# A change to a kernel

A Trainium2 kernel in Tile. Each change is traced through the code before it is run; then its result is given, and at the end why.

## The inputs

From the reference program:

~~~python
kernel_name = 'mk_adj_preln_d2_adj_512_5e125e'
~~~

The reference program's inputs, by name, type and shape:

~~~text
x: float32 [128, 128, 512]
adj: float32 [128, 128, 128]
L0_gnn_W1: float32 [1024, 512]
L0_gnn_b1: float32 [1024]
L0_gnn_gamma: float32 [1024]
L0_gnn_beta: float32 [1024]
L0_gnn_W2: float32 [512, 1024]
L0_gnn_b2: float32 [512]
L1_gnn_W: float32 [512, 1024]
~~~

## The kernel

This version passes the check below.

~~~python
from contextlib import ExitStack
import concourse.bass as bass
import concourse.tile as tile
from concourse import mybir
from concourse._compat import with_exitstack
FP = mybir.dt.float32
AF = mybir.ActivationFunctionType
ALU = mybir.AluOpType
AX = mybir.AxisListType
PSUM = bass.MemoryType.PSUM
DRAM = bass.MemoryType.DRAM
EPS_LN = 1e-5
EPS_DEG = 1e-6
TINY = 1.1754943508222875e-38
@with_exitstack
def gnn_kernel(
    ctx: ExitStack,
    tc: tile.TileContext,
    x: bass.AP,
    adj: bass.AP,
    w1t: bass.AP,
    b1: bass.AP,
    gamma: bass.AP,
    beta: bass.AP,
    w2t: bass.AP,
    b2: bass.AP,
    wt: bass.AP,
    out: bass.AP,
):
    nc = tc.nc
    N, C, D = x.shape
    DH = w1t.shape[1]
    P = 128
    KD, KH = D // P, DH // P
    assert C == P and D == 512 and DH == 2 * D
    const = ctx.enter_context(tc.tile_pool(name="const", bufs=1))
    pool = ctx.enter_context(tc.tile_pool(name="pool", bufs=2))
    dram = ctx.enter_context(tc.tile_pool(name="dram", bufs=3, space=DRAM))
    psum = ctx.enter_context(tc.tile_pool(name="psum", bufs=7, space=PSUM))
    psmall = ctx.enter_context(tc.tile_pool(name="psmall", bufs=1, space=PSUM))
    def bank(name):
        return psum.tile([P, 512], FP, tag="ps", name=name)
    X, ADJ, ADJB = {}, {}, {}
    B = 32
    Q = P // B
    def load_blocks(dst, src):
        for j in range(Q):
            nc.sync.dma_start(
                out=dst[B * j : B * (j + 1), :].rearrange("b (i a) -> b i a", a=B),
                in_=src.rearrange("(i b) (j a) -> j b i a", b=B, a=B)[j],
            )
    def spread_blocks(dst, src, width, tag):
        K = width // P
        t = pool.tile([P, width], FP, tag=tag + "bt", name="bt")
        nc.vector.transpose(t, src)
        d = dram.tile([P, width], FP, tag=tag + "d", name="scratch")
        nc.sync.dma_start(out=d, in_=t)
        for jj in range(Q):
            for i in range(Q):
                nc.sync.dma_start(
                    out=dst[B * jj : B * (jj + 1), :, B * i : B * (i + 1)],
                    in_=d[B * i : B * (i + 1)].rearrange("a (j k b) -> j a k b", j=Q, k=K)[jj],
                )
    def load(b):
        X[b] = pool.tile([P, D], FP, tag="x", name="x_t", bufs=5)
        ADJ[b] = pool.tile([P, P], FP, tag="adj", name="adj_t", bufs=4)
        ADJB[b] = pool.tile([P, P], FP, tag="adjb", name="adjb", bufs=4)
        nc.sync.dma_start(out=ADJ[b], in_=adj[b])
        load_blocks(ADJB[b], adj[b])
        nc.sync.dma_start(out=X[b], in_=x[b])
    w1 = const.tile([P, KD, DH], FP, name="w1")
    w2 = const.tile([P, KH, D], FP, name="w2")
    w3 = const.tile([P, 2 * KD, D], FP, name="w3")
    b1_bc = const.tile([P, DH], FP, name="b1_bc")
    b2_bc = const.tile([P, D], FP, name="b2_bc")
    gb = const.tile([P, 2, KH], FP, name="gb")
    nc.scalar.dma_start(out=w1, in_=w1t.rearrange("(k p) h -> p k h", p=P))
    nc.scalar.dma_start(out=b1_bc, in_=b1.partition_broadcast(P))
    for jj in range(Q):
        part = slice(B * jj, B * (jj + 1))
        for i, v in enumerate((gamma, beta)):
            src = v.rearrange("(l a) (j h) -> j a h l", a=B, j=Q)[jj]
            for h in range(2):
                nc.gpsimd.dma_start(out=gb[part, i, 4 * h : 4 * h + 4], in_=src[:, h, :])
        nc.gpsimd.dma_start(out=w2[part], in_=w2t.rearrange("(j k a) o -> j a k o", j=Q, a=B)[jj])
    nc.gpsimd.dma_start(out=b2_bc, in_=b2.partition_broadcast(P))
    for jj in range(Q):
        nc.gpsimd.dma_start(out=w3[B * jj : B * (jj + 1), :KD, :],
                            in_=wt[:D].rearrange("(j k a) o -> j a k o", j=Q, a=B)[jj])
    nc.gpsimd.dma_start(out=w3[:, KD:, :], in_=wt[D:].rearrange("(k p) o -> p k o", p=P))
    eps = const.tile([P, 1], FP, name="eps")
    nc.vector.memset(eps, EPS_LN)
    betas = const.tile([P, KH, P], FP, name="betas")
    c0 = const.tile([P, D], FP, name="c0")
    def prepare_w2():
        nc.vector.tensor_copy(betas, gb[:, 1, :].unsqueeze(2).to_broadcast([P, KH, P]))
        pc = bank("pc")
        for k in range(KH):
            nc.tensor.matmul(pc, betas[:, k, :], w2[:, k, :], start=(k == 0), stop=(k == KH - 1))
        nc.vector.tensor_copy(c0, pc)
        for k in range(KH):
            nc.vector.tensor_scalar(w2[:, k, :], w2[:, k, :], gb[:, 0, k : k + 1], None, ALU.mult)
    def ln_stats(src, width, tag):
        st = pool.tile([P, width // 512, 6], FP, tag=tag + "st", name="st")
        for i in range(width // 512):
            nc.vector.bn_stats(st[:, i, :], src[:, i * 512 : (i + 1) * 512])
        mv = pool.tile([P, 2], FP, tag=tag + "mv", name="mv", bufs=3)
        nc.vector.bn_aggr(mv, st.rearrange("p i s -> p (i s)"))
        sd = pool.tile([P, 1], FP, tag=tag + "sd", name="sd", bufs=3)
        nc.scalar.activation(sd, mv[:, 1:2], AF.Sqrt, bias=eps)
        return mv, sd
    def ln_scale(mv, sd, tag):
        rs = pool.tile([P, 2], FP, tag=tag + "rs", name="rs", bufs=3)
        nc.vector.reciprocal(rs[:, 0:1], sd)
        nc.vector.scalar_tensor_tensor(rs[:, 1:2], mv[:, 0:1], -1.0, rs[:, 0:1], ALU.mult, ALU.mult)
        return rs
    def ln_relu(dst, src, mv, sd, tag):
        rs = ln_scale(mv, sd, tag)
        nc.scalar.activation(dst, src, AF.Relu, bias=rs[:, 1:2], scale=rs[:, 0:1])
    ST1, ST2, ST3 = {}, {}, {}
    HT, ANB, ANT, SB, S, DN = ({} for _ in range(6))
    H0, XB, Z1, R, NT, G, X1, H3, H3T, AGT = ({} for _ in range(10))
    def stats_and_incidence(b):
        ST1[b] = ln_stats(X[b], D, "l1")
        a = ADJ.pop(b)
        deg = pool.tile([P, 1], FP, tag="deg", name="deg")
        nc.vector.tensor_reduce(deg, a, AX.X, ALU.add)
        rdeg = pool.tile([P, 1], FP, tag="rdeg", name="rdeg")
        nc.vector.tensor_scalar(rdeg, deg, EPS_DEG, None, ALU.max)
        nc.vector.reciprocal(rdeg, rdeg)
        an = pool.tile([P, P], FP, tag="an", name="an")
        nc.vector.tensor_scalar(an, a, rdeg, None, ALU.mult)
        d = dram.tile([P, P], FP, tag="and", name="an_scratch")
        nc.sync.dma_start(out=d, in_=an)
        ANB[b] = pool.tile([P, P], FP, tag="anb", name="anb")
        load_blocks(ANB[b], d)
        at = pool.tile([P, P], FP, tag="adjt", name="adjt")
        nc.vector.transpose(at, ADJB.pop(b))
        HT[b] = pool.tile([P, P], FP, tag="ht", name="ht", bufs=3)
        cnt = pool.tile([P, 1], FP, tag="cnt", name="cnt")
        nc.vector.tensor_scalar(HT[b], at, 0.0, None, ALU.not_equal, ALU.add, accum_out=cnt)
        be = pool.tile([P, 1], FP, tag="be", name="be")
        nc.vector.tensor_scalar(be, cnt, 1.0, None, ALU.max)
        nc.vector.reciprocal(be, be)
        SB[b] = pool.tile([P, P + 1], FP, tag="sb", name="sb", bufs=3)
        nc.vector.tensor_scalar(SB[b][:, :P], HT[b], be, None, ALU.mult)
        nc.vector.tensor_copy(SB[b][:, P : P + 1], at[:, 0:1])
    def norm_and_transposes(b):
        H0[b] = pool.tile([P, D], FP, tag="h0", name="h0", bufs=4)
        ln_relu(H0[b], X[b], *ST1.pop(b), "l1")
        ANT[b] = pool.tile([P, P], FP, tag="ant", name="ant", bufs=13)
        nc.vector.transpose(ANT[b], ANB.pop(b))
        XB[b] = pool.tile([P, D], FP, tag="xb", name="xb", bufs=11)
        nc.gpsimd.tensor_tensor(XB[b], X.pop(b), H0[b], ALU.add)
    def node_matrix(b):
        ps = psmall.tile([P, P + 1], FP, tag="ps_s", name="ps_s")
        nc.tensor.matmul(ps, HT.pop(b), SB.pop(b), start=True, stop=True)
        S[b] = pool.tile([P, P], FP, tag="s", name="s", bufs=11)
        nc.scalar.activation(S[b], ps[:, :P], AF.Copy)
        dn = pool.tile([P, 1], FP, tag="dn", name="dn")
        nc.vector.tensor_copy(dn, ps[:, P : P + 1])
        inv = pool.tile([P, 1], FP, tag="inv", name="inv")
        nc.vector.tensor_scalar(inv, dn, TINY, None, ALU.max)
        nc.vector.reciprocal(inv, inv)
        DN[b] = pool.tile([P, 1], FP, tag="dinv", name="dinv", bufs=11)
        nc.vector.scalar_tensor_tensor(DN[b], dn, 0.0, inv, ALU.is_gt, ALU.mult)
    def conv1_nodes(b):
        pz = bank("pz1")
        h = H0.pop(b)
        for k in range(KD):
            nc.tensor.matmul(pz[:, k * P : (k + 1) * P], h[:, k * P : (k + 1) * P], S[b],
                             start=True, stop=True)
        Z1[b] = pool.tile([P, KD, P], FP, tag="z1", name="z1")
        nc.scalar.activation(Z1[b].rearrange("p k c -> p (k c)"), pz, AF.Copy)
    def conv1_weights(b):
        z = Z1.pop(b)
        R[b] = pool.tile([P, DH], FP, tag="r", name="r", bufs=4)
        for j in range(DH // 512):
            cols = slice(j * 512, (j + 1) * 512)
            po = bank("po1")
            for k in range(KD):
                nc.tensor.matmul(po, z[:, k, :], w1[:, k, cols], start=(k == 0), stop=(k == KD - 1))
            nc.vector.scalar_tensor_tensor(R[b][:, cols], po, DN[b], b1_bc[:, cols], ALU.mult, ALU.add)
        nc.scalar.activation(R[b], R[b], AF.Relu)
    def inner_stats(b):
        ST2[b] = ln_stats(R[b], DH, "l2")
    def inner_norm(b):
        mv, sd = ST2.pop(b)
        rs = pool.tile([P, 1], FP, tag="l2rs", name="l2rs")
        nc.vector.reciprocal(rs, sd)
        nc.vector.tensor_scalar(R[b], R[b], mv[:, 0:1], rs, ALU.subtract, ALU.mult)
    def inner_transposes(b):
        NT[b] = pool.tile([P, KH, P], FP, tag="nt", name="nt", bufs=3)
        spread_blocks(NT[b], R.pop(b), DH, "n")
    def conv2_weights(b):
        n = NT.pop(b)
        pg = bank("pg")
        for k in range(KH):
            nc.tensor.matmul(pg, n[:, k, :], w2[:, k, :], start=(k == 0), stop=(k == KH - 1))
        G[b] = pool.tile([P, D], FP, tag="g", name="g")
        nc.vector.tensor_tensor(G[b], pg, c0, ALU.add)
        nc.gpsimd.tensor_tensor(XB[b], XB[b], b2_bc, ALU.add)
    def conv2_nodes(b):
        py = bank("py")
        nc.tensor.matmul(py, S.pop(b), G.pop(b), start=True, stop=True)
        X1[b] = pool.tile([P, D], FP, tag="x1", name="x1", bufs=5)
        nc.vector.scalar_tensor_tensor(X1[b], py, DN.pop(b), XB.pop(b), ALU.mult, ALU.add)
        ST3[b] = ln_stats(X1[b], D, "l3")
    def norm_layer1(b):
        H3[b] = pool.tile([P, D], FP, tag="h3", name="h3", bufs=3)
        ln_relu(H3[b], X1[b], *ST3.pop(b), "l3")
        H3T[b] = pool.tile([P, KD, P], FP, tag="h3t", name="h3t", bufs=4)
        spread_blocks(H3T[b], H3[b], D, "h")
    def aggregate(b):
        h, an = H3.pop(b), ANT.pop(b)
        pa = bank("pag")
        for k in range(KD):
            nc.tensor.matmul(pa[:, k * P : (k + 1) * P], h[:, k * P : (k + 1) * P], an,
                             start=True, stop=True)
        AGT[b] = pool.tile([P, KD, P], FP, tag="agt", name="agt")
        nc.scalar.activation(AGT[b].rearrange("p k c -> p (k c)"), pa, AF.Copy)
    def finish(b):
        h, g = H3T.pop(b), AGT.pop(b)
        po = bank("po2")
        for k in range(2 * KD):
            lhs = h[:, k, :] if k < KD else g[:, k - KD, :]
            nc.tensor.matmul(po, lhs, w3[:, k, :], start=(k == 0), stop=(k == 2 * KD - 1))
        o = pool.tile([P, D], FP, tag="o", name="o", bufs=3)
        nc.vector.scalar_tensor_tensor(o, po, 0.0, X1.pop(b), ALU.max, ALU.add)
        nc.sync.dma_start(out=out[b], in_=o)
    ahead = 2
    stages = [
        (0, load),
        (ahead, stats_and_incidence),
        (ahead + 1, norm_and_transposes),
        (ahead + 2, node_matrix),
        (ahead + 3, conv1_nodes),
        (ahead + 4, conv1_weights),
        (ahead + 5, inner_stats),
        (ahead + 6, inner_norm),
        (ahead + 7, inner_transposes),
        (ahead + 9, conv2_weights),
        (ahead + 10, conv2_nodes),
        (ahead + 11, norm_layer1),
        (ahead + 12, aggregate),
        (ahead + 13, finish),
    ]
    for t in range(N + stages[-1][0]):
        if t == ahead + 5:
            prepare_w2()
        if t < N:
            load(t)
        for lag, stage in reversed(stages[1:]):
            if 0 <= t - lag < N:
                stage(t - lag)
_OUT = ((128, 128, 512), "float32")
def kernel(x, adj, L0_gnn_W1, L0_gnn_b1, L0_gnn_gamma, L0_gnn_beta, L0_gnn_W2, L0_gnn_b2, L1_gnn_W):
    import numpy as np
    import concourse.bacc as bacc
    from concourse.bass_utils import run_bass_kernel_spmd
    given = {
        "x": np.asarray(x),
        "adj": np.asarray(adj),
        "w1t": np.asarray(L0_gnn_W1).T,
        "b1": np.asarray(L0_gnn_b1),
        "gamma": np.asarray(L0_gnn_gamma).reshape(-1, 128).T,
        "beta": np.asarray(L0_gnn_beta).reshape(-1, 128).T,
        "w2t": np.asarray(L0_gnn_W2).T,
        "b2": np.asarray(L0_gnn_b2),
        "wt": np.asarray(L1_gnn_W).T,
    }
    nc = bacc.Bacc("TRN2", target_bir_lowering=False, num_devices=1)
    arrays, args = {}, []
    for name, a in given.items():
        a = np.ascontiguousarray(a)
        arrays[f"in_{name}_dram"] = a
        args.append(nc.dram_tensor(f"in_{name}_dram", a.shape, mybir.dt.from_np(a.dtype), kind="ExternalInput").ap())
    shape, dtype = _OUT
    args.append(nc.dram_tensor("out_dram", shape, mybir.dt.from_np(np.dtype(dtype)), kind="ExternalOutput").ap())
    with tile.TileContext(nc) as tc:
        gnn_kernel(tc, *args)
    r = run_bass_kernel_spmd(nc, [arrays], core_ids=[0])
    return r.results[0]["out_dram"]
~~~

## The check

Each version is built for the chip and then run in the instruction-level simulator with its race detector on. The run must end, and the outputs must be finite and agree with the reference within bounds. A version can fail by a data race, a semaphore race, a deadlock, NaN or inf, wrong values, a read of memory that it has not written, or a refusal by the build. The simulator fills memory that was never written with NaN and refuses most reads of bytes that still belong to an earlier tile. Tile gives a tile its slot at its first write; tiles of one tag take their slots in the order in which the code first writes them, while other ready work may be reordered; a deadlock over slots is found when the kernel is built. The race detector takes semaphore waits and drains, with what follows from them, as order. Queue order serves between TensorE's matmuls and transposes, except in the row-tile case below; on another engine it does not order a compute instruction's write after an earlier compute instruction's read, whatever the distance. It also counts as data races, when nothing orders them, two engines on one PSUM bank and 32-partition quadrant, reads included; two matmuls from different row tiles of one tiling mode into one bank and quadrant; and two Pool instructions in which different Q7 cores both read or both write the same 16 partitions, the cores being counted from each operand's start partition. A wait on an engine's compute instruction covers its earlier compute instructions. Most reads of SBUF or PSUM bytes last written under another tensor's name are refused, padding included.

## Change 1, to the kernel above

~~~diff
--- before.py
+++ after.py
@@ -4,6 +4,7 @@
 from concourse import mybir
 from concourse._compat import with_exitstack
 FP = mybir.dt.float32
+FR = mybir.dt.float32r
 AF = mybir.ActivationFunctionType
 ALU = mybir.AluOpType
 AX = mybir.AxisListType
@@ -12,6 +13,8 @@
 EPS_LN = 1e-5
 EPS_DEG = 1e-6
 TINY = 1.1754943508222875e-38
+DOWN = 1.0 - 2.0**-13
+ONE_UP = 1.0 + 2.0**-12
 @with_exitstack
 def gnn_kernel(
     ctx: ExitStack,
@@ -31,228 +34,427 @@
     N, C, D = x.shape
     DH = w1t.shape[1]
     P = 128
+    B = 32
+    Q = P // B
     KD, KH = D // P, DH // P
     assert C == P and D == 512 and DH == 2 * D
+    ADD, SUB, MUL, MAX, AND = ALU.add, ALU.subtract, ALU.mult, ALU.max, ALU.bitwise_and
+    copy = nc.scalar.activation
     const = ctx.enter_context(tc.tile_pool(name="const", bufs=1))
-    pool = ctx.enter_context(tc.tile_pool(name="pool", bufs=2))
+    pool = ctx.enter_context(tc.tile_pool(name="pool", bufs=1))
     dram = ctx.enter_context(tc.tile_pool(name="dram", bufs=3, space=DRAM))
-    psum = ctx.enter_context(tc.tile_pool(name="psum", bufs=7, space=PSUM))
-    psmall = ctx.enter_context(tc.tile_pool(name="psmall", bufs=1, space=PSUM))
+    psum = ctx.enter_context(tc.tile_pool(name="psum", bufs=6, space=PSUM))
     def bank(name):
-        return psum.tile([P, 512], FP, tag="ps", name=name)
-    X, ADJ, ADJB = {}, {}, {}
-    B = 32
-    Q = P // B
+        return psum.tile([P, 512], FP, tag="w", name=name)
+    def small_bank(name):
+        return psum.tile([P, 512], FP, tag="n", name=name, bufs=2)
+    b1_bc = const.tile([P, DH], FP, name="b1_bc")
+    b2_bc = const.tile([P, D], FP, name="b2_bc")
+    c0 = const.tile([P, D], FP, name="c0")
+    gb = const.tile([P, 2, KH], FP, name="gb")
+    eps = const.tile([P, 1], FP, name="eps")
+    nc.vector.memset(eps, EPS_LN)
+    def parts(tag, k, n):
+        return {m: const.tile([P, k, n], FP, name=tag + m) for m in "hld"}
+    w1, w2, w3 = parts("w1", KD, DH), parts("w2", KH, D), parts("w3", KD, DH)
+    RAW = {}
+    def raw(key, tag, chunks):
+        RAW[key] = t = pool.tile([P, chunks, 512], FP, tag=tag, name="raw")
+        return t
+    def split_weight(w, key, ks, cols, eng):
+        h, l, d = (w[m][:, ks, cols].bitcast(FR) for m in "hld")
+        a = RAW.pop(key)
+        copy(h, a, AF.Copy, scale=DOWN)
+        eng.tensor_tensor(l, a, h, SUB)
+        copy(l, l, AF.Copy, scale=4096.0)
+        eng.tensor_tensor(d, l, h, SUB)
+    HALVES = slice(0, 512), slice(512, 1024)
+    PAIRS = tuple(slice(k, k + 2) for k in range(0, KH, 2))
+    def load_w1():
+        src = w1t.rearrange("(k p) h -> p k h", p=P)
+        for half in range(2):
+            for i in range(2):
+                t = raw((1, half, i), ("r", "t1", "t2", "t3")[2 * half + i], 2)
+                nc.scalar.dma_start(out=t, in_=src[:, PAIRS[i], HALVES[half]])
+    def split_w1():
+        for half in range(2):
+            for i in range(2):
+                split_weight(w1, (1, half, i), PAIRS[i], HALVES[half],
+                             (nc.vector, nc.gpsimd)[half * i])
+    W2_TILES = ((0, 2, "t1"), (2, 2, "t2"), (4, 2, "t3"), (6, 1, "h1"), (7, 1, "h2"))
+    def load_w2():
+        src = w2t.rearrange("(j k a) o -> j a k o", j=Q, a=B)
+        for k, n, tag in W2_TILES:
+            t = raw((2, k), tag, n)
+            for j in range(Q):
+                nc.sync.dma_start(out=t[B * j : B * (j + 1)], in_=src[j, :, k : k + n])
+    def scale_w2():
+        for k, n, _ in W2_TILES:
+            for i in range(n):
+                t = RAW[2, k][:, i, :]
+                copy(t, t, AF.Copy, scale=vector_of(1, k + i))
+    def split_w2():
+        for k, n, _ in W2_TILES:
+            split_weight(w2, (2, k), slice(k, k + n), slice(0, D), nc.vector)
+    ROUNDS = tuple(tuple((c // KD, c % KD) for c in range(3 * i, min(3 * i + 3, 2 * KD)))
+                   for i in range(3))
+    def load_w3(i):
+        src = wt.rearrange("(n j k a) o -> n j a k o", n=2, j=Q, a=B)
+        for (half, k), tag in zip(ROUNDS[i], ("h1", "h2", "h3")):
+            t = raw((3, half, k), tag, 1)
+            for j in range(Q):
+                nc.sync.dma_start(out=t[B * j : B * (j + 1), 0], in_=src[1 - half, j, :, k])
+    def split_w3(i):
+        for half, k in ROUNDS[i]:
+            split_weight(w3, (3, half, k), slice(k, k + 1), HALVES[half], nc.gpsimd)
+    def load_small():
+        for dst, src in ((b1_bc, b1), (b2_bc, b2)):
+            nc.sync.dma_start(out=dst, in_=src.partition_broadcast(P))
+        for j in range(Q):
+            for i, v in enumerate((beta, gamma)):
+                nc.sync.dma_start(
+                    out=gb[B * j : B * (j + 1), i].rearrange("a (l m) -> a l m", m=2),
+                    in_=v.rearrange("(l a) (j m) -> j a l m", a=B, j=Q)[j])
+    def vector_of(i, k):
+        c = 2 * (k % 4) + k // 4
+        return gb[:, i, c : c + 1]
+    def chunk_of_w2(k):
+        return RAW[2, k][:, 0, :] if k > 5 else RAW[2, k - k % 2][:, k % 2, :]
+    def beta_row():
+        acc = pool.tile([P, D], FP, tag="A", name="acc")
+        ones = pool.tile([P, P], FP, tag="ant", name="ones", bufs=4)
+        nc.gpsimd.memset(ones, 1.0)
+        part = pool.tile([P, D], FP, tag="B", name="part")
+        for k in range(KH):
+            t = part if k else acc
+            nc.gpsimd.tensor_scalar(t, chunk_of_w2(k), vector_of(0, k), None, MUL)
+            if k:
+                nc.gpsimd.tensor_tensor(acc, acc, part, ADD)
+        pc = small_bank("pc")
+        nc.tensor.matmul(pc, ones, acc, start=True, stop=True)
+        nc.vector.tensor_copy(c0, pc)
+    X, ADJ, ADJB, ANT = {}, {}, {}, {}
     def load_blocks(dst, src):
         for j in range(Q):
             nc.sync.dma_start(
-                out=dst[B * j : B * (j + 1), :].rearrange("b (i a) -> b i a", a=B),
+                out=dst[B * j : B * (j + 1)].rearrange("b (i a) -> b i a", a=B),
                 in_=src.rearrange("(i b) (j a) -> j b i a", b=B, a=B)[j],
             )
-    def spread_blocks(dst, src, width, tag):
-        K = width // P
-        t = pool.tile([P, width], FP, tag=tag + "bt", name="bt")
-        nc.vector.transpose(t, src)
-        d = dram.tile([P, width], FP, tag=tag + "d", name="scratch")
-        nc.sync.dma_start(out=d, in_=t)
-        for jj in range(Q):
-            for i in range(Q):
-                nc.sync.dma_start(
-                    out=dst[B * jj : B * (jj + 1), :, B * i : B * (i + 1)],
-                    in_=d[B * i : B * (i + 1)].rearrange("a (j k b) -> j a k b", j=Q, k=K)[jj],
-                )
-    def load(b):
-        X[b] = pool.tile([P, D], FP, tag="x", name="x_t", bufs=5)
-        ADJ[b] = pool.tile([P, P], FP, tag="adj", name="adj_t", bufs=4)
-        ADJB[b] = pool.tile([P, P], FP, tag="adjb", name="adjb", bufs=4)
-        nc.sync.dma_start(out=ADJ[b], in_=adj[b])
-        load_blocks(ADJB[b], adj[b])
-        nc.sync.dma_start(out=X[b], in_=x[b])
-    w1 = const.tile([P, KD, DH], FP, name="w1")
-    w2 = const.tile([P, KH, D], FP, name="w2")
-    w3 = const.tile([P, 2 * KD, D], FP, name="w3")
-    b1_bc = const.tile([P, DH], FP, name="b1_bc")
-    b2_bc = const.tile([P, D], FP, name="b2_bc")
-    gb = const.tile([P, 2, KH], FP, name="gb")
-    nc.scalar.dma_start(out=w1, in_=w1t.rearrange("(k p) h -> p k h", p=P))
-    nc.scalar.dma_start(out=b1_bc, in_=b1.partition_broadcast(P))
-    for jj in range(Q):
-        part = slice(B * jj, B * (jj + 1))
-        for i, v in enumerate((gamma, beta)):
-            src = v.rearrange("(l a) (j h) -> j a h l", a=B, j=Q)[jj]
-            for h in range(2):
-                nc.gpsimd.dma_start(out=gb[part, i, 4 * h : 4 * h + 4], in_=src[:, h, :])
-        nc.gpsimd.dma_start(out=w2[part], in_=w2t.rearrange("(j k a) o -> j a k o", j=Q, a=B)[jj])
-    nc.gpsimd.dma_start(out=b2_bc, in_=b2.partition_broadcast(P))
-    for jj in range(Q):
-        nc.gpsimd.dma_start(out=w3[B * jj : B * (jj + 1), :KD, :],
-                            in_=wt[:D].rearrange("(j k a) o -> j a k o", j=Q, a=B)[jj])
-    nc.gpsimd.dma_start(out=w3[:, KD:, :], in_=wt[D:].rearrange("(k p) o -> p k o", p=P))
-    eps = const.tile([P, 1], FP, name="eps")
-    nc.vector.memset(eps, EPS_LN)
-    betas = const.tile([P, KH, P], FP, name="betas")
-    c0 = const.tile([P, D], FP, name="c0")
-    def prepare_w2():
-        nc.vector.tensor_copy(betas, gb[:, 1, :].unsqueeze(2).to_broadcast([P, KH, P]))
-        pc = bank("pc")
-        for k in range(KH):
-            nc.tensor.matmul(pc, betas[:, k, :], w2[:, k, :], start=(k == 0), stop=(k == KH - 1))
-        nc.vector.tensor_copy(c0, pc)
-        for k in range(KH):
-            nc.vector.tensor_scalar(w2[:, k, :], w2[:, k, :], gb[:, 0, k : k + 1], None, ALU.mult)
-    def ln_stats(src, width, tag):
-        st = pool.tile([P, width // 512, 6], FP, tag=tag + "st", name="st")
-        for i in range(width // 512):
-            nc.vector.bn_stats(st[:, i, :], src[:, i * 512 : (i + 1) * 512])
-        mv = pool.tile([P, 2], FP, tag=tag + "mv", name="mv", bufs=3)
-        nc.vector.bn_aggr(mv, st.rearrange("p i s -> p (i s)"))
-        sd = pool.tile([P, 1], FP, tag=tag + "sd", name="sd", bufs=3)
-        nc.scalar.activation(sd, mv[:, 1:2], AF.Sqrt, bias=eps)
-        return mv, sd
-    def ln_scale(mv, sd, tag):
-        rs = pool.tile([P, 2], FP, tag=tag + "rs", name="rs", bufs=3)
-        nc.vector.reciprocal(rs[:, 0:1], sd)
-        nc.vector.scalar_tensor_tensor(rs[:, 1:2], mv[:, 0:1], -1.0, rs[:, 0:1], ALU.mult, ALU.mult)
-        return rs
-    def ln_relu(dst, src, mv, sd, tag):
-        rs = ln_scale(mv, sd, tag)
-        nc.scalar.activation(dst, src, AF.Relu, bias=rs[:, 1:2], scale=rs[:, 0:1])
-    ST1, ST2, ST3 = {}, {}, {}
-    HT, ANB, ANT, SB, S, DN = ({} for _ in range(6))
-    H0, XB, Z1, R, NT, G, X1, H3, H3T, AGT = ({} for _ in range(10))
-    def stats_and_incidence(b):
-        ST1[b] = ln_stats(X[b], D, "l1")
-        a = ADJ.pop(b)
-        deg = pool.tile([P, 1], FP, tag="deg", name="deg")
-        nc.vector.tensor_reduce(deg, a, AX.X, ALU.add)
-        rdeg = pool.tile([P, 1], FP, tag="rdeg", name="rdeg")
-        nc.vector.tensor_scalar(rdeg, deg, EPS_DEG, None, ALU.max)
-        nc.vector.reciprocal(rdeg, rdeg)
-        an = pool.tile([P, P], FP, tag="an", name="an")
-        nc.vector.tensor_scalar(an, a, rdeg, None, ALU.mult)
-        d = dram.tile([P, P], FP, tag="and", name="an_scratch")
-        nc.sync.dma_start(out=d, in_=an)
-        ANB[b] = pool.tile([P, P], FP, tag="anb", name="anb")
-        load_blocks(ANB[b], d)
-        at = pool.tile([P, P], FP, tag="adjt", name="adjt")
-        nc.vector.transpose(at, ADJB.pop(b))
-        HT[b] = pool.tile([P, P], FP, tag="ht", name="ht", bufs=3)
-        cnt = pool.tile([P, 1], FP, tag="cnt", name="cnt")
-        nc.vector.tensor_scalar(HT[b], at, 0.0, None, ALU.not_equal, ALU.add, accum_out=cnt)
-        be = pool.tile([P, 1], FP, tag="be", name="be")
-        nc.vector.tensor_scalar(be, cnt, 1.0, None, ALU.max)
-        nc.vector.reciprocal(be, be)
-        SB[b] = pool.tile([P, P + 1], FP, tag="sb", name="sb", bufs=3)
-        nc.vector.tensor_scalar(SB[b][:, :P], HT[b], be, None, ALU.mult)
-        nc.vector.tensor_copy(SB[b][:, P : P + 1], at[:, 0:1])
-    def norm_and_transposes(b):
-        H0[b] = pool.tile([P, D], FP, tag="h0", name="h0", bufs=4)
-        ln_relu(H0[b], X[b], *ST1.pop(b), "l1")
-        ANT[b] = pool.tile([P, P], FP, tag="ant", name="ant", bufs=13)
-        nc.vector.transpose(ANT[b], ANB.pop(b))
-        XB[b] = pool.tile([P, D], FP, tag="xb", name="xb", bufs=11)
-        nc.gpsimd.tensor_tensor(XB[b], X.pop(b), H0[b], ALU.add)
-    def node_matrix(b):
-        ps = psmall.tile([P, P + 1], FP, tag="ps_s", name="ps_s")
-        nc.tensor.matmul(ps, HT.pop(b), SB.pop(b), start=True, stop=True)
-        S[b] = pool.tile([P, P], FP, tag="s", name="s", bufs=11)
-        nc.scalar.activation(S[b], ps[:, :P], AF.Copy)
-        dn = pool.tile([P, 1], FP, tag="dn", name="dn")
-        nc.vector.tensor_copy(dn, ps[:, P : P + 1])
-        inv = pool.tile([P, 1], FP, tag="inv", name="inv")
-        nc.vector.tensor_scalar(inv, dn, TINY, None, ALU.max)
+    def load_x(g):
+        X[g] = pool.tile([P, D], FP, tag="x", name="x_t", bufs=6)
+        nc.sync.dma_start(out=X[g], in_=x[g])
+    def load_adj(g):
+        ADJ[g] = pool.tile([P, P], FP, tag="adj", name="adj_t")
+        nc.sync.dma_start(out=ADJ[g], in_=adj[g])
+    def load_adjb(g):
+        ADJB[g] = pool.tile([P, P], FP, tag="adjb", name="adjb", bufs=2)
+        load_blocks(ADJB[g], adj[g])
+    NM, SD, RS = {}, {}, {}
+    def centre(key, sums, width):
+        NM[key] = nm = pool.tile([P, 1], FP, tag=f"nm{key[0]}", name="nm", bufs=2)
+        copy(nm, sums, AF.Copy, scale=-1.0 / width)
+    def spread(key, src, junk, width):
+        ss = pool.tile([P, 1], FP, tag=f"ss{key[0]}", name="ss", bufs=2)
+        copy(junk, src, AF.Square, bias=NM[key], accum_out=ss)
+        SD[key] = sd = pool.tile([P, 1], FP, tag=f"sd{key[0]}", name="sd", bufs=2)
+        copy(sd, ss, AF.Sqrt, bias=eps, scale=1.0 / width)
+    def sums(key, src, junk, width, func=AF.Identity):
+        sm = pool.tile([P, 1], FP, tag=f"sm{key[0]}", name="sm", bufs=2)
+        copy(junk, src, func, accum_out=sm)
+        centre(key, sm, width)
+    def scales(g, kind):
+        key = kind, g
+        RS[key] = rs = pool.tile([P, 2], FP, tag=f"rs{kind}", name="rs", bufs=2)
+        nc.vector.reciprocal(rs[:, 0:1], SD.pop(key))
+        nc.vector.tensor_tensor(rs[:, 1:2], NM.pop(key), rs[:, 0:1], MUL)
+    def normalise(key, dst, src, func):
+        rs = RS.pop(key)
+        copy(dst, src, func, bias=rs[:, 1:2], scale=rs[:, 0:1])
+    SB, HT, S, DN, H0, Z, PZ = ({} for _ in range(7))
+    def mean_operator(g):
+        a = ADJ.pop(g)
+        deg = pool.tile([P, 1], FP, tag="deg", name="deg", bufs=2)
+        nc.vector.tensor_reduce(deg, a, AX.X, ADD)
+        nc.vector.tensor_scalar(deg, deg, EPS_DEG, None, MAX)
+        nc.vector.reciprocal(deg, deg)
+        nc.vector.tensor_scalar(a, a, deg, None, MUL)
+        ADJ[g] = a
+    def mean_out(g):
+        ANT[g] = trip_out(ADJ.pop(g), "an")
+    def mean_in(g):
+        d = ANT[g]
+        ANT[g] = pool.tile([P, P], FP, tag="anb", name="anb")
+        load_blocks(ANT[g], d)
+    def mean_transpose(g):
+        anb = ANT[g]
+        ANT[g] = pool.tile([P, P], FP, tag="ant", name="ant", bufs=4)
+        nc.vector.transpose(ANT[g], anb)
+    def incidence(g):
+        HT[g] = at = pool.tile([P, P], FP, tag="ht", name="adjt")
+        nc.vector.transpose(at, ADJB.pop(g))
+        SB[g] = sb = pool.tile([P, P + 1], FP, tag="sb", name="sb")
+        nc.vector.tensor_copy(sb[:, P : P + 1], at[:, 0:1])
+        nc.vector.tensor_scalar(at, at, 0.0, None, ALU.not_equal)
+        cnt = pool.tile([P, 1], FP, tag="cnt", name="cnt", bufs=2)
+        nc.vector.tensor_reduce(cnt, at, AX.X, ADD)
+        nc.vector.tensor_scalar(cnt, cnt, 1.0, None, MAX)
+        nc.vector.reciprocal(cnt, cnt)
+        nc.vector.tensor_scalar(sb[:, :P], at, cnt, None, MUL)
+    def node_matrix(g):
+        ps = small_bank("ps_s")
+        nc.tensor.matmul(ps[:, : P + 1], HT.pop(g), SB.pop(g), start=True, stop=True)
+        S[g] = pool.tile([P, P], FP, tag="s", name="s", bufs=4)
+        copy(S[g], ps[:, :P], AF.Copy)
+        inv = pool.tile([P, 1], FP, tag="inv", name="inv", bufs=2)
+        w = ps[:, P : P + 1]
+        nc.vector.tensor_scalar(inv, w, TINY, None, MAX)
         nc.vector.reciprocal(inv, inv)
-        DN[b] = pool.tile([P, 1], FP, tag="dinv", name="dinv", bufs=11)
-        nc.vector.scalar_tensor_tensor(DN[b], dn, 0.0, inv, ALU.is_gt, ALU.mult)
-    def conv1_nodes(b):
-        pz = bank("pz1")
-        h = H0.pop(b)
+        DN[g] = dn = pool.tile([P, 2], FP, tag="dinv", name="dinv", bufs=6)
+        nc.vector.scalar_tensor_tensor(dn[:, 0:1], w, 0.0, inv, ALU.is_gt, MUL)
+        nc.vector.tensor_scalar(dn[:, 1:2], dn[:, 0:1], ONE_UP, None, MUL)
+    def x_sums(g):
+        H0[g] = pool.tile([P, D], FP, tag="B", name="h0")
+        sums((1, g), X[g], H0[g], D)
+        spread((1, g), X[g], H0[g], D)
+    def x_norm(g):
+        normalise((1, g), H0[g], X[g], AF.Relu)
+    def residual(g):
+        nc.gpsimd.tensor_tensor(X[g], X[g], H0[g], ADD)
+        nc.gpsimd.tensor_tensor(X[g], X[g], b2_bc, ADD)
+    def conv1_nodes(g):
+        PZ[g] = z = small_bank("pz")
         for k in range(KD):
-            nc.tensor.matmul(pz[:, k * P : (k + 1) * P], h[:, k * P : (k + 1) * P], S[b],
+            nc.tensor.matmul(z[:, k * P : (k + 1) * P], H0[g][:, k * P : (k + 1) * P], S[g],
                              start=True, stop=True)
-        Z1[b] = pool.tile([P, KD, P], FP, tag="z1", name="z1")
-        nc.scalar.activation(Z1[b].rearrange("p k c -> p (k c)"), pz, AF.Copy)
-    def conv1_weights(b):
-        z = Z1.pop(b)
-        R[b] = pool.tile([P, DH], FP, tag="r", name="r", bufs=4)
-        for j in range(DH // 512):
-            cols = slice(j * 512, (j + 1) * 512)
-            po = bank("po1")
-            for k in range(KD):
-                nc.tensor.matmul(po, z[:, k, :], w1[:, k, cols], start=(k == 0), stop=(k == KD - 1))
-            nc.vector.scalar_tensor_tensor(R[b][:, cols], po, DN[b], b1_bc[:, cols], ALU.mult, ALU.add)
-        nc.scalar.activation(R[b], R[b], AF.Relu)
-    def inner_stats(b):
-        ST2[b] = ln_stats(R[b], DH, "l2")
-    def inner_norm(b):
-        mv, sd = ST2.pop(b)
-        rs = pool.tile([P, 1], FP, tag="l2rs", name="l2rs")
-        nc.vector.reciprocal(rs, sd)
-        nc.vector.tensor_scalar(R[b], R[b], mv[:, 0:1], rs, ALU.subtract, ALU.mult)
-    def inner_transposes(b):
-        NT[b] = pool.tile([P, KH, P], FP, tag="nt", name="nt", bufs=3)
-        spread_blocks(NT[b], R.pop(b), DH, "n")
-    def conv2_weights(b):
-        n = NT.pop(b)
-        pg = bank("pg")
-        for k in range(KH):
-            nc.tensor.matmul(pg, n[:, k, :], w2[:, k, :], start=(k == 0), stop=(k == KH - 1))
-        G[b] = pool.tile([P, D], FP, tag="g", name="g")
-        nc.vector.tensor_tensor(G[b], pg, c0, ALU.add)
-        nc.gpsimd.tensor_tensor(XB[b], XB[b], b2_bc, ALU.add)
-    def conv2_nodes(b):
-        py = bank("py")
-        nc.tensor.matmul(py, S.pop(b), G.pop(b), start=True, stop=True)
-        X1[b] = pool.tile([P, D], FP, tag="x1", name="x1", bufs=5)
-        nc.vector.scalar_tensor_tensor(X1[b], py, DN.pop(b), XB.pop(b), ALU.mult, ALU.add)
-        ST3[b] = ln_stats(X1[b], D, "l3")
-    def norm_layer1(b):
-        H3[b] = pool.tile([P, D], FP, tag="h3", name="h3", bufs=3)
-        ln_relu(H3[b], X1[b], *ST3.pop(b), "l3")
-        H3T[b] = pool.tile([P, KD, P], FP, tag="h3t", name="h3t", bufs=4)
-        spread_blocks(H3T[b], H3[b], D, "h")
-    def aggregate(b):
-        h, an = H3.pop(b), ANT.pop(b)
-        pa = bank("pag")
-        for k in range(KD):
-            nc.tensor.matmul(pa[:, k * P : (k + 1) * P], h[:, k * P : (k + 1) * P], an,
-                             start=True, stop=True)
-        AGT[b] = pool.tile([P, KD, P], FP, tag="agt", name="agt")
-        nc.scalar.activation(AGT[b].rearrange("p k c -> p (k c)"), pa, AF.Copy)
-    def finish(b):
-        h, g = H3T.pop(b), AGT.pop(b)
-        po = bank("po2")
-        for k in range(2 * KD):
-            lhs = h[:, k, :] if k < KD else g[:, k - KD, :]
-            nc.tensor.matmul(po, lhs, w3[:, k, :], start=(k == 0), stop=(k == 2 * KD - 1))
-        o = pool.tile([P, D], FP, tag="o", name="o", bufs=3)
-        nc.vector.scalar_tensor_tensor(o, po, 0.0, X1.pop(b), ALU.max, ALU.add)
-        nc.sync.dma_start(out=out[b], in_=o)
-    ahead = 2
-    stages = [
-        (0, load),
-        (ahead, stats_and_incidence),
-        (ahead + 1, norm_and_transposes),
-        (ahead + 2, node_matrix),
-        (ahead + 3, conv1_nodes),
-        (ahead + 4, conv1_weights),
-        (ahead + 5, inner_stats),
-        (ahead + 6, inner_norm),
-        (ahead + 7, inner_transposes),
-        (ahead + 9, conv2_weights),
-        (ahead + 10, conv2_nodes),
-        (ahead + 11, norm_layer1),
-        (ahead + 12, aggregate),
-        (ahead + 13, finish),
-    ]
-    for t in range(N + stages[-1][0]):
-        if t == ahead + 5:
-            prepare_w2()
-        if t < N:
-            load(t)
-        for lag, stage in reversed(stages[1:]):
-            if 0 <= t - lag < N:
-                stage(t - lag)
+    def conv1_high(g):
+        Z[g] = z = pool.tile([P, 3, KD, P], FP, tag="z", name="z")
+        h, l, d = (z[:, i].rearrange("p k c -> p (k c)").bitcast(FR) for i in range(3))
+        pz = PZ.pop(g)
+        copy(h, pz, AF.Copy, scale=DOWN)
+        def low():
+            nc.vector.tensor_tensor(l, pz, h, SUB)
+        def rest():
+            nc.vector.scalar_tensor_tensor(d, h, 2.0**-12, l, MUL, SUB)
+        PZ[g] = low, rest
+    def conv1_low(g):
+        PZ[g][0]()
+    def conv1_rest(g):
+        PZ.pop(g)[1]()
+        z = Z[g].bitcast(FR)
+        Z[g] = [lambda k, i=i: z[:, i, k, :] for i in range(3)]
+    def product(left, w, kk, cols, main=None, name="p"):
+        wr = [w[m].bitcast(FR) for m in "hld"]
+        pm, pd = bank(name + "m"), bank(name + "d")
+        for i in range(2):
+            for k in range(kk):
+                nc.tensor.matmul(pm, left[i](k), wr[i][:, k, cols], start=(i == 0 and k == 0),
+                                 stop=(i == 1 and k == kk - 1))
+        main(pm)
+        for k in range(kk):
+            nc.tensor.matmul(pd, left[2](k), wr[2][:, k, cols], start=(k == 0),
+                             stop=(k == kk - 1), skip_group_check=True)
+        return pd
+    R, PR, NT, N_LEFT, G, PG, PY, H3, H3T, H_LEFT, GB, PB, OP = ({} for _ in range(13))
+    def conv1_weights(g, half):
+        if half == 0:
+            R[g] = pool.tile([P, DH], FP, tag="r", name="r")
+        cols = HALVES[half]
+        r, dn = R[g][:, cols], DN[g]
+        PR[g, half] = product(Z[g], w1, KD, cols,
+                              lambda pm: copy(r, pm, AF.Copy, scale=dn[:, 1:2]), "r")
+    def conv1_out(g, half):
+        cols = HALVES[half]
+        r, dn = R[g][:, cols], DN[g]
+        nc.vector.scalar_tensor_tensor(r, PR.pop((g, half)), dn[:, 0:1], r, MUL, ADD)
+        nc.gpsimd.tensor_tensor(r, r, b1_bc[:, cols], ADD)
+    def inner_sums(g):
+        sums((2, g), R[g], R[g], DH, AF.Relu)
+        spread((2, g), R[g], pool.tile([P, DH], mybir.dt.bfloat16, tag="hbt", name="junk"), DH)
+    def inner_norm(g):
+        normalise((2, g), R[g], R[g], AF.Identity)
+    def trip_out(src, name):
+        d = dram.tile(list(src.shape), FP, tag=name + "d", name=name + "_scratch")
+        nc.sync.dma_start(out=d, in_=src)
+        return d
+    def trip_in(d, tag, name):
+        width = d.shape[1]
+        t = pool.tile([P, Q, width // P, B], FP, tag=tag, name=name + "b")
+        for j in range(Q):
+            nc.sync.dma_start(out=t[B * j : B * (j + 1)].rearrange("b i k a -> b i (k a)"),
+                              in_=d.rearrange("(i b) (j e) -> j b i e", b=B, j=Q)[j])
+        return t
+    def turned(t, tag, name):
+        nt = pool.tile([P, t.shape[2], P], FP, tag=tag, name=name + "t")
+        nc.vector.transpose(nt.rearrange("p k (i b) -> p k i b", b=B),
+                            t.rearrange("p i k a -> p k i a"))
+        return nt
+    def inner_out(g):
+        NT[g] = trip_out(R.pop(g), "n")
+    def inner_in(g):
+        NT[g] = trip_in(NT[g], "t2", "n")
+    SPLIT = {}
+    def split_high(key, a, tags):
+        h, l, d = ([list(a.shape), FP, tag, key[0] + m] for tag, m in zip(tags, "hld"))
+        def part(shape, dtype, tag, name):
+            return pool.tile(shape, dtype, tag=tag, name=name).bitcast(FR)
+        h = part(*h)
+        copy(h, a, AF.Copy, scale=DOWN)
+        def low():
+            SPLIT[key] = part(*l)
+            nc.gpsimd.tensor_tensor(SPLIT[key], a, h, SUB)
+        def rest():
+            low = SPLIT.pop(key)
+            t = part(*d)
+            nc.vector.scalar_tensor_tensor(t, h, 2.0**-12, low, MUL, SUB)
+            return [lambda k, v=v: v[:, k, :] for v in (h, low, t)]
+        return low, rest
+    def inner_turn(g):
+        NT[g] = turned(NT[g], "t1", "n")
+    def inner_high(g):
+        NT[g] = split_high(("n", g), NT[g], ("t3", "t2", "t1"))
+    def inner_low(g):
+        NT[g][0]()
+    def inner_rest(g):
+        N_LEFT[g] = NT.pop(g)[1]()
+    def conv2_weights(g):
+        G[g] = t = pool.tile([P, D], FP, tag="A", name="g")
+        PG[g] = product(N_LEFT.pop(g), w2, KH, slice(0, D),
+                        lambda pm: copy(t, pm, AF.Copy, scale=ONE_UP), "g")
+    def conv2_weights_out(g):
+        nc.vector.tensor_tensor(G[g], PG.pop(g), G[g], ADD)
+    def conv2_bias(g):
+        nc.gpsimd.tensor_tensor(G[g], G[g], c0, ADD)
+    def conv2_nodes(g):
+        PY[g] = py = small_bank("py")
+        nc.tensor.matmul(py, S.pop(g), G.pop(g), start=True, stop=True)
+    def conv2_out(g):
+        nc.vector.scalar_tensor_tensor(X[g], PY.pop(g), DN.pop(g)[:, 0:1], X[g], MUL, ADD)
+    def layer1_sums(g):
+        H3[g] = pool.tile([P, D], FP, tag="A", name="h3")
+        sums((3, g), X[g], H3[g], D)
+        spread((3, g), X[g], H3[g], D)
+    def layer1_norm(g):
+        normalise((3, g), H3[g], X[g], AF.Relu)
+    def layer1_trip_out(g):
+        H3T[g] = trip_out(H3.pop(g), "h")
+    def layer1_trip_in(g):
+        H3T[g] = trip_in(H3T[g], "hbt", "h")
+    def layer1_turn(g):
+        H3T[g] = turned(H3T[g], "h1", "h")
+    def layer1_high(g):
+        H3T[g] = split_high(("h", g), H3T[g], ("h2", "h3", "h1"))
+    def layer1_low(g):
+        H3T[g][0]()
+    def layer1_rest(g):
+        H_LEFT[g] = H3T.pop(g)[1]()
+    def layer1_mean(g):
+        GB[g] = t = pool.tile([P, D], FP, tag="B", name="gb_t")
+        PB[g] = product(H_LEFT[g], w3, KD, slice(0, 512),
+                        lambda pm: copy(t, pm, AF.Copy, scale=ONE_UP), "b")
+    def layer1_mean_out(g):
+        nc.vector.tensor_tensor(GB[g], PB.pop(g), GB[g], ADD)
+    def layer1_self(g):
+        o = pool.tile([P, D], FP, tag="A", name="o")
+        OP[g] = o, product(H_LEFT.pop(g), w3, KD, slice(512, 1024),
+                           lambda pm: copy(o, pm, AF.Copy, scale=ONE_UP), "a")
+    def aggregate(g):
+        nc.tensor.matmul(OP[g][1], ANT.pop(g), GB.pop(g), start=False, stop=True,
+                         skip_group_check=True)
+    def finish(g):
+        o, pd = OP.pop(g)
+        nc.vector.tensor_tensor(o, pd, o, ADD)
+        nc.vector.scalar_tensor_tensor(X[g], o, 0.0, X[g], MAX, ADD)
+        nc.sync.dma_start(out=out[g], in_=X.pop(g))
+    def step(s):
+        def do(f, g, *a):
+            if 0 <= g < N:
+                f(g, *a)
+        do(load_x, s + 2)
+        do(load_adjb, s + 3)
+        do(load_adj, s)
+        do(conv2_bias, s - 2)
+        do(residual, s + 1)
+        do(layer1_rest, s - 3)
+        do(conv1_weights, s, 0)
+        do(inner_turn, s - 1)
+        do(conv1_out, s, 0)
+        do(inner_high, s - 1)
+        do(inner_low, s - 1)
+        do(conv2_nodes, s - 2)
+        do(conv2_out, s - 2)
+        do(mean_operator, s)
+        do(mean_out, s)
+        do(conv1_weights, s, 1)
+        do(conv1_out, s, 1)
+        do(conv1_nodes, s + 1)
+        do(layer1_sums, s - 2)
+        do(scales, s - 2, 3)
+        do(conv1_high, s + 1)
+        do(layer1_norm, s - 2)
+        do(layer1_trip_out, s - 2)
+        do(mean_in, s)
+        do(inner_rest, s - 1)
+        do(conv1_low, s + 1)
+        do(layer1_mean, s - 3)
+        do(layer1_mean_out, s - 3)
+        do(conv1_rest, s + 1)
+        do(inner_sums, s)
+        do(layer1_self, s - 3)
+        do(scales, s, 2)
+        do(inner_norm, s)
+        do(layer1_trip_in, s - 2)
+        do(inner_out, s)
+        do(aggregate, s - 3)
+        do(finish, s - 3)
+        do(x_sums, s + 2)
+        do(incidence, s + 2)
+        do(scales, s + 2, 1)
+        do(x_norm, s + 2)
+        do(conv2_weights, s - 1)
+        do(layer1_turn, s - 2)
+        do(layer1_high, s - 2)
+        do(layer1_low, s - 2)
+        do(mean_transpose, s)
+        do(inner_in, s)
+        do(conv2_weights_out, s - 1)
+        do(node_matrix, s + 2)
+    with tc.manual_schedule():
+        load_w1()
+        load_x(0)
+        load_adjb(0)
+        load_x(1)
+        load_adjb(1)
+        load_small()
+        for g in range(2):
+            incidence(g)
+            node_matrix(g)
+        x_sums(0)
+        scales(0, 1)
+        x_norm(0)
+        conv1_nodes(0)
+        conv1_high(0)
+        conv1_low(0)
+        conv1_rest(0)
+        residual(0)
+        x_sums(1)
+        scales(1, 1)
+        x_norm(1)
+        split_w1()
+        load_adjb(2)
+        load_w2()
+        beta_row()
+        step(0)
+        scale_w2()
+        split_w2()
+        load_w3(0)
+        split_w3(0)
+        step(1)
+        load_w3(1)
+        split_w3(1)
+        load_w3(2)
+        split_w3(2)
+        for s in range(2, N + 3):
+            step(s)
 _OUT = ((128, 128, 512), "float32")
 def kernel(x, adj, L0_gnn_W1, L0_gnn_b1, L0_gnn_gamma, L0_gnn_beta, L0_gnn_W2, L0_gnn_b2, L1_gnn_W):
     import numpy as np
~~~

### Trace

**Step 1, the diff in order.**
- Header: adds `FR`, `DOWN` and `ONE_UP`.
- Pools: `pool` goes to `bufs=1`. PSUM becomes tag `w` with 6 banks and tag `n` with 2.
- Constants: `w1`, `w2` and `w3` are each held as three parts `h`, `l`, `d`.
- Weight loading: raw chunks borrow the tags `r`, `t1`-`t3` and `h1`-`h3`. `beta_row` takes `A`, `B` and `ant`.
- Statistics: `bn_stats` is replaced by ScalarE sums with `accum_out`.
- `product`: two float32r groups in two `w` banks. `aggregate` adds to one of them.
- Transposes: `trip_out`, `trip_in` and `turned` replace `spread_blocks`.
- Driver: `step(s)` inside `tc.manual_schedule()`, with a prologue.

**Step 2, is there space?** The constants per partition:
- three weights at 3 x 16384 = 147456
- `b1_bc` 4096, `b2_bc` 2048, `c0` 2048
- `gb` 64, `eps` 32 if padded

These make 155744. The pool:
- `r` 4096, `t1`-`t3` 12288, `h1`-`h3` 6144
- `A` and `B` 4096, `x` 12288
- `adj` 512, `adjb` 1024, `anb` 512, `ant` 2048
- `ht` 512, `sb` 544, `s` 2048, `z` 6144, `hbt` 2048
- 42 small slots at 32 bytes, 1344

These make 55648. The total is 211392 against about 208 KiB (the Trainium skill, "SBUF — State Buffer"). It fits by about 1400 bytes, given 32-byte padding. PSUM is 6 + 2 = 8 banks, exactly full.

**Step 3, does the split arithmetic return the product?** Left parts are `h`, `l`, `h/4096 - l`. Right parts are `H`, `L = 4096*low`, `L - H`. Then `pm = hH + lL`, and `pd = hL/4096 - hH/4096 - lL + lH`. Scaling `pm` by `ONE_UP` adds `hH/4096 + lL/4096`. The sum is `hH + h*low + lH + l*low`. `conv1_weights` uses `dn[:, 1:2]`, which is DN times `ONE_UP`, and `conv1_out` uses `dn[:, 0:1]` on `pd`. Both agree with the identity.

**Step 4, are the layouts kept?** `trip_in` puts R[32i+b, 256j+32k+a] at t[32j+b, i, k, a]. `turned` swaps a and b, giving nt[32j+a, k, 32i+b]. `load_w2` reads row 256j+32k+a, so they match. For `gb`, k = 4m+l lies in column 2l+m, which is `2 * (k % 4) + k // 4`. Index 0 is beta and index 1 gamma, as `beta_row` and `scale_w2` use them. For `w3`, half 0 reads `src[1]`, the neighbour weights, as `layer1_mean` wants.

**Step 5, may `aggregate` add to `pd`?** It writes with `start=False` into the bank whose bits the `pd` group set, and no other tile shares that bank. The mean is moved behind the weight product, `ANT.T @ (h W)`, which equals the former order. The statistics also hold: NM is minus the mean, `Square` with that bias gives the centred sum, and `rs[:, 1:2]` is NM/sd.

**Step 6, tag `B` in the prologue.** It has one slot. The writers in code order are:
- `x_sums(0)`: H0[0], read by `x_norm(0)`, `conv1_nodes(0)` and `residual(0)`, all before the next writer.
- `x_sums(1)`: H0[1], normalised by `x_norm(1)`.
- `beta_row()`: `part = pool.tile([P, D], FP, tag="B", name="part")`, first written at k = 1 by `nc.gpsimd.tensor_scalar`.

Who still reads H0[1] when `part` wants the slot? `step(0)` comes after `beta_row()`. In it `do(residual, s + 1)` runs `residual(1)`, whose first line is `nc.gpsimd.tensor_tensor(X[g], X[g], H0[g], ADD)`. `do(conv1_nodes, s + 1)` also reads H0[1], on TensorE. Both readers stand after the write of `part`.

**Step 7, can another order save it?** The write of `part` waits for the release of H0[1]. That release waits for `residual(1)`, which is on the same Pool queue behind the write of `part`. The block is under `tc.manual_schedule()`, so the written order is kept on each engine at least. The Trainium skill ("PSUM — Partial Sum Buffer") calls the GpSimdE queue strict FIFO, so the later instruction cannot overtake. The cycle is Pool `part` write -> release of H0[1] -> Pool `residual(1)` -> Pool `part` write. The printed code does not leave the scheduler free to move `residual(1)` ahead; it asks for the opposite.

**Step 8, tag `t2`.** `load_w2` puts chunks 2-3 into it, released by `split_w2()` after `step(0)`. Inside `step(0)`, `do(inner_in, s)` loads NT[0] into `t2` on the sync queue. Does this cycle as well? `scale_w2` and `split_w2` run on ScalarE and VectorE and need none of the sync DMAs behind it. The instructions left in `step(0)` do not read NT[0] either. With order kept per engine it clears. With one global order it would be a second cycle of the same kind.

**Step 9, the other borrowed tags.** `r`, `t1`, `t2` and `t3` from `load_w1` are freed by `split_w1` before `load_w2` and `step(0)` write them. `h1` and `h2` are freed by `split_w2` before `load_w3(0)`. Each `split_w3(i)` precedes the next load, and `layer1_turn(0)` first needs `h1` in `step(2)`. `A` holds only `acc` before G[0] in `step(1)`. `ones` takes one of four `ant` slots and is finished after `pc`.

**Step 10, a middle step of `A` and `B`.** In step s, `A` passes through G[s-2] (read by `conv2_nodes`), H3[s-2] (read by `layer1_trip_out`), `o` of s-3 (read by `finish`) and G[s-1]. Each last read stands before the next write. `B` passes from H0[s+1] (read by `residual` and `conv1_nodes`) to `gb_t` of s-3 (read by `aggregate`) to H0[s+2]. The steady loop is sound. Only the prologue breaks the pattern, because `beta_row` comes between the norm of graph 1 and its readers.

**Step 11, weighing.** Arithmetic, layouts and space hold on the printed lines. The first fault should be the single slot of tag `B`: `part` needs it while H0[1] still has a reader behind it on the same queue. Tile is expected to find this as a slot deadlock at build. What remains uncertain is how much freedom `manual_schedule` leaves, and the unseen checks on float32r operands.

Verdict before the run: it deadlocks (chance of passing: 17 in 100).

### Result

The version deadlocked.

~~~text
DeadlockException: Deadlock detected!
Tile part_241 (needed by I-243, InstTensorScalarPtr from kernel.py::130) is waiting for a slot of tag 'B' of pool 'pool' (bufs=1); all of that tag's slots are held by h0_179.
If the tiles on a line above must be live at the same time, raise bufs= for their tag or give some of them another tag.
  line 482, in kernel: with tile.TileContext(nc) as tc:
~~~

## Trying a fix

Steps 6 and 7 already found this fault. `part_241` is the tile of `beta_row`, `h0_179` is H0[1] from `x_sums(1)`, and I-243 is the Pool `tensor_scalar` that first writes `part`, stuck on tag `B` with bufs=1. The repair has to give `part` a slot with no reader still to come.

~~~diff
--- before.py
+++ after.py
@@ -125,5 +125,5 @@
         ones = pool.tile([P, P], FP, tag="ant", name="ones", bufs=4)
         nc.gpsimd.memset(ones, 1.0)
-        part = pool.tile([P, D], FP, tag="B", name="part")
+        part = pool.tile([P, D], FP, tag="h3", name="part")
         for k in range(KH):
             t = part if k else acc
~~~

Tag `h3` is empty during `beta_row`: `W2_TILES` uses only `h1` and `h2`, and `load_w3(0)` writes `h3` later. Both shapes take 2048 bytes, so the space total stays. H0[1] keeps `B` until `residual(1)` and `conv1_nodes(1)`. The main risk is step 8: `inner_in(0)` wants `t2` before `split_w2` frees it, which clears only with order kept per engine. Checks on float32r operands, hidden so far, weigh too. Chance of passing: 77 in 100.

The patched version passed the check.

The run confirms that moving `part` off tag `B` breaks the cycle, and that `inner_in(0)` can wait for `t2`; the patched version was not run on a chip. The patch cures the fault for the check and keeps the whole change. It only makes the third chunk of `load_w3(0)` wait for the last read of `part`. "uses only `h1` and `h2`" holds among the `h` tags: `W2_TILES` also uses `t1`, `t2` and `t3`. The code shows no other place to mend.

## Why change 1 failed

The deciding rule is the check's statement that a tile gets its slot at its first write, so a one-slot tag passes on only when its holder's last reader can run. Before the change, H0 had its own tag with `bufs=4`, and `prepare_w2` borrowed no pipeline tag from `pool`: it worked in the constant tile `betas` and a PSUM bank.

On a chip. The build stops while the instructions are being ordered, so no program exists and nothing reaches a chip.

The trace in hindsight. The trace's forecast was right, and by the real cause. Step 6 decided it by listing the writers of `B` against the readers of H0[1]; step 7 closed the cycle through the Pool queue. One detail of step 6 is false: `x_norm(0)` does not read H0[0], it reads X[0] and writes H0[0]; the conclusion does not rest on it. The space sum recounts to 155744 + 55648 = 211392, and the 42 small slots are right. Step 7 rested on a guess about `manual_schedule`, that "the written order is kept on each engine at least"; the reported deadlock bears it out for this case. Step 8 left a possible second cycle on `t2` open. The patched version keeps those lines and passes, so that doubt is settled, as is the one about float32r operands.

To carry over. When set-up code borrows a one-slot tag from a manually scheduled pipeline, list the live tile's remaining readers. A reader that stands behind the borrowing write on the same engine queue, or that otherwise depends on that write, closes a cycle; a later reader on another engine that does not depend on it need not, as tag `t2` shows.
